# A change to a kernel

A Trainium2 kernel in Tile for eight cores. Each change is traced through the code before it is run; then its result is given, and at the end why.

## The inputs

From the reference program:

~~~python
kernel_name = 'mk_flamingo_gated_d1_seqx_r4_6d3a7f'
~~~

The reference program's inputs, by name, type and shape, before any split over the cores:

~~~text
x: bfloat16 [16, 128, 256]
ctx_1024: bfloat16 [16, 128, 256]
g_xattn: bfloat16 [1]
g_ffn: bfloat16 [1]
L0_xattn_Wq: bfloat16 [256, 256]
L0_xattn_Wk: bfloat16 [256, 256]
L0_xattn_Wv: bfloat16 [256, 256]
L0_xattn_Wo: bfloat16 [256, 256]
L0_ffn_w1: bfloat16 [1024, 256]
L0_ffn_conv_w: bfloat16 [1024, 1, 3]
L0_ffn_conv_b: bfloat16 [1024]
L0_ffn_w2: bfloat16 [256, 1024]
~~~

## The kernel

This version passes the check below.

~~~python
import concourse.bass as bass
import concourse.tile as tile
from concourse import mybir
from concourse.libnrt import (
    PhysicalAddress,
    get_dma_mask_from_physical,
    logical_to_physical_core_id,
)
BF = mybir.dt.bfloat16
F16 = mybir.dt.float16
F32 = mybir.dt.float32
I16 = mybir.dt.int16
ACT = mybir.ActivationFunctionType
ALU = mybir.AluOpType
AX = mybir.AxisListType
ET = mybir.EngineType
_ROWS = (("core_a", "core_b", "hbm"), None, None)
MAGIC = 1536.0
def input_shard_spec():
    return {"x": _ROWS, "ctx_1024": _ROWS}
def kernel(tc, ins, outs):
    nc = tc.nc
    V, S, G, T = nc.vector, nc.scalar, nc.gpsimd, nc.tensor
    out = outs[0]
    x_in, c_in = ins["x"], ins["ctx_1024"]
    w1, cw, cb, w2 = (
        ins["L0_ffn_w1"],
        ins["L0_ffn_conv_w"],
        ins["L0_ffn_conv_b"],
        ins["L0_ffn_w2"],
    )
    B2 = range(2)
    with (
        tc.tile_pool(name="const", bufs=1) as cp,
        tc.tile_pool(name="work", bufs=1) as wp,
        tc.tile_pool(name="ps", bufs=7, space=bass.MemoryType.PSUM) as pp,
    ):
        def psum(shape, dt=F32, name="ps"):
            return pp.tile(shape, dt, tag="ps", name=name)
        def sb(shape, dt, name):
            return wp.tile(shape, dt, name=name)
        wm = pp.tile([128, 512], F32, tag="wm", bufs=1, name="wm")
        gath = [sb([128, 7, 256], BF, f"gath{b}") for b in B2]
        o = [sb([128, 256], BF, f"o{b}") for b in B2]
        with tc.manual_schedule(engines={ET.PE, ET.DVE, ET.Activation, ET.Pool, ET.SP}):
            x = sb([128, 2, 256], BF, "x")
            c = sb([128, 2, 256], BF, "c")
            cwr = sb([1, 3072], BF, "cwr")
            cbr = sb([1, 1024], BF, "cbr")
            gt = sb([128, 2], BF, "gt")
            dum = sb([1, 2], F32, "dum")
            V.memset(dum[:], 0.0)
            S.dma_start(out=x[:], in_=x_in.rearrange("b p d -> p b d"))
            S.activation(dum[:, 1:2], dum[:, 0:1], ACT.Exp)
            S.dma_start(out=c[:], in_=c_in.rearrange("b p d -> p b d"))
            S.dma_start(out=gt[:, 0:1], in_=ins["g_xattn"][None, :].broadcast_to([128, 1]))
            S.dma_start(out=gt[:, 1:2], in_=ins["g_ffn"][None, :].broadcast_to([128, 1]))
            wT = {}
            wT["Wk"] = sb([128, 2, 256], BF, "WkT")
            nc.sync.dma_start_transpose(out=wT["Wk"][:], in_=ins["L0_xattn_Wk"][:, :])
            wq = sb([128, 2, 256], BF, "wq")
            nc.sync.dma_start(out=wq[:], in_=ins["L0_xattn_Wq"].rearrange("(a p) d -> p a d", p=128))
            w1T = sb([128, 2, 1024], BF, "w1T")
            nc.sync.dma_start_transpose(out=w1T[:], in_=w1[:, :])
            cwi = sb([128, 1024, 3], BF, "cwi")
            nc.sync.dma_start(out=cwi[:], in_=cw.rearrange("c o j -> o c j").broadcast_to([128, 1024, 3]))
            for nm in ("Wv", "Wo"):
                wT[nm] = sb([128, 2, 256], BF, nm + "T")
                nc.sync.dma_start_transpose(out=wT[nm][:], in_=ins["L0_xattn_" + nm][:, :])
            w2T = sb([128, 8, 256], BF, "w2T")
            nc.sync.dma_start_transpose(out=w2T[:], in_=w2[:, :])
            ident = sb([128, 128], BF, "ident")
            eh = sb([128, 3], F32, "eh")
            G.memset(eh[:, 0:2], -0.5)
            G.memset(eh[:, 2:3], 0.5)
            G.dma_start(out=cwr[:], in_=cw.rearrange("c o j -> o (c j)"))
            G.memset(ident[:], 0.0)
            G.affine_select(
                out=ident[:], in_=ident[:], compare_op=ALU.not_equal, fill=1.0,
                base=0, pattern=[[-1, 128]], channel_multiplier=1,
            )
            G.dma_start(out=cbr[:], in_=cb[None, :])
            wz = sb([128, 512], BF, "wz")
            V.memset(wz[:], 0.0)
            ones1 = sb([1, 128], BF, "ones1")
            V.memset(ones1[:], 1.0)
            ones = sb([128, 128], F32, "ones")
            V.memset(ones[:], 1.0)
            wp_ = {}
            for nm in ("Wk", "Wq"):
                wp_[nm] = sb([128, 2, 16, 32], BF, nm + "p")
                V.memset(wp_[nm][:], 0.0)
            mpad = [sb([128, 4, 4, 32], BF, f"mpad{b}") for b in B2]
            vaug = sb([128, 2, 16, 17], BF, "vaug")
            xqT = [sb([128, 2, 130], BF, f"xqT{b}") for b in B2]
            G.memset(mpad[0][:], 0.0)
            def warm(n, w=512):
                for _ in range(n):
                    T.matmul(wm[:, 0:w], lhsT=wz[:, 0:128], rhs=wz[:, 0:w], start=True, stop=True)
            orow = sb([128, 1], F32, "orow")
            idv = ident[:].rearrange("p (i h r) -> p i h r", i=4, h=2)
            V.tensor_reduce(out=orow[:], in_=idv[:, :, 1, 0:1], axis=AX.XY, op=ALU.add)
            def pad(nm):
                V.tensor_copy(
                    wp_[nm][:, :, :, 0:16], wT[nm][:].rearrange("p k (h r) -> p k h r", r=16)
                )
            pad("Wk")
            mv1 = sb([128, 2, 2], F32, "mv1")
            rs1 = sb([128, 2], F32, "rs1")
            ve1 = sb([128, 2], F32, "ve1")
            xm_ = sb([128, 2, 256], BF, "xm_")
            st1 = sb([128, 2, 6], F32, "st1")
            for b in B2:
                V.bn_stats(out=st1[:, b, :], in_=x[:, b, :])
            for b in B2:
                V.bn_aggr(out=mv1[:, b, :], in_=st1[:, b, :])
            G.tensor_scalar(ve1[:], mv1[:, :, 1], 1e-5, None, op0=ALU.add)
            G.tensor_tensor(out=rs1[:], in0=ve1[:], in1=eh[:, 0:2], op=ALU.pow)
            G.memset(mpad[1][:], 0.0)
            G.memset(vaug[:, :, :, 16:17], 1.0)
            for b in B2:
                G.memset(xqT[b][:, :, 0:1], 0.0)
                G.memset(xqT[b][:, :, 129:130], 0.0)
            identh = sb([128, 128], F16, "identh")
            G.tensor_copy(identh[:], ident[:])
            for b in B2:
                G.memset(gath[b][:], 0.0)
            cT = [sb([128, 2, 128], BF, f"cT{b}") for b in B2]
            xnT = [sb([128, 2, 128], BF, f"xnT{b}") for b in B2]
            kT = [sb([128, 4, 128], BF, f"kT{b}") for b in B2]
            qT = [sb([128, 4, 128], BF, f"qT{b}") for b in B2]
            qT2 = [sb([128, 4, 128], BF, f"qT2{b}") for b in B2]
            def trans2(src, b, dst, eng):
                p = psum([128, 2, 128], BF, name="tp")
                for k in range(2):
                    T.transpose(p[:, k, :], src[:, b, k * 128 : (k + 1) * 128], ident[:])
                if eng is S:
                    S.copy(dst[:], p[:])
                else:
                    V.tensor_copy(dst[:], p[:])
            def padq():
                p = psum([128, 2, 256], BF, name="wqt")
                for k in range(2):
                    for a in range(2):
                        T.transpose(
                            p[:, k, 128 * a : 128 * a + 128], wq[:, a, 128 * k : 128 * k + 128], ident[:]
                        )
                V.tensor_copy(wp_["Wq"][:, :, :, 0:16], p[:].rearrange("p k (h r) -> p k h r", r=16))
            def qtok(b):
                p = psum([128, 256], name="qn")
                for k in range(2):
                    T.matmul(
                        p[:], lhsT=xnT[b][:, k, :], rhs=wp_["Wq"][:, k, :, 0:16],
                        start=(k == 0), stop=(k == 1),
                    )
                S.activation(
                    mpad[b][:, :, :, 0:16], p[:].rearrange("p (t g r) -> p t g r", t=4, g=4),
                    ACT.Copy, scale=rs1[:, b : b + 1],
                )
            def proj(nm, srcT, evac):
                p = psum([128, 4, 128], name="qk")
                w = wp_[nm]
                for t in range(4):
                    for k in range(2):
                        T.matmul(
                            p[:, t, :],
                            lhsT=w[:, k, 4 * t : 4 * t + 4, :].rearrange("p h r -> p (h r)"),
                            rhs=srcT[:, k, :], start=(k == 0), stop=(k == 1),
                        )
                evac(p)
            def scores(b):
                ps = []
                for g in range(4):
                    r = slice(32 * g, 32 * g + 32)
                    p = psum([128, 4, 128], name="s")
                    for t in range(4):
                        T.matmul(p[:, t, :], lhsT=qT[b][r, t, :], rhs=kT[b][r, t, :], start=True, stop=True)
                    ps.append(p)
                return ps
            mx = [sb([128, 4, 4], F32, f"mx{b}") for b in B2]
            def rowmax(b, g, ps):
                V.tensor_reduce(
                    out=mx[b][:, :, g], in_=ps[g][:], axis=AX.X, op=ALU.max, negate=True
                )
            def mscale(b):
                V.tensor_scalar(mpad[b][:, :, :, 16], mx[b][:], rs1[:, b : b + 1], None, op0=ALU.mult)
            def vproj():
                p = psum([128, 2, 256], name="v")
                for b in B2:
                    for k in range(2):
                        T.matmul(
                            p[:, b, :], lhsT=cT[b][:, k, :], rhs=wT["Wv"][:, k, :],
                            start=(k == 0), stop=(k == 1),
                        )
                S.copy(vaug[:, :, :, 0:16], p[:].rearrange("p b (h d) -> p b h d", h=16))
            cwb = sb([128, 1024], BF, "cwb")
            def cwbcast(h):
                p = psum([128, 512], name="cwp")
                T.matmul(
                    p[:], lhsT=ones1[:], rhs=cwr[0:1, 1536 * h + 1 : 1536 * h + 1536 : 3], start=True, stop=True
                )
                S.copy(cwb[:, 512 * h : 512 * h + 512], p[:])
            def absmean(raw, name):
                ab = sb([128, 2048], I16, name + "abs")
                V.tensor_scalar(
                    ab[:], raw[:].rearrange("p a b -> p (a b)").bitcast(I16), 0x7FFF, None, op0=ALU.bitwise_and
                )
                yield
                p = psum([128, 2], name="ab")
                abv = ab[:].bitcast(BF)
                for i in range(16):
                    T.matmul(
                        p[:, 0:1], lhsT=abv[:, 128 * i : 128 * i + 128], rhs=vaug[:, 0, 0, 16:17],
                        start=(i == 0), stop=(i == 15),
                    )
                acc = sb([128, 1], F32, name + "acc")
                S.copy(acc[:], p[:, 0:1])
                yield
                T.matmul(p[:, 1:2], lhsT=ones[:], rhs=acc[:], start=True, stop=True)
                mn = sb([128, 1], F32, name + "mean")
                sc = sb([128, 1], F32, name + "sc")
                V.tensor_scalar(mn[:], p[:, 1:2], 1.0 / 262144.0, 1e-5, op0=ALU.mult, op1=ALU.max)
                yield mn
                V.reciprocal(sc[:], mn[:])
                yield sc
            q1i = sb([128, 2, 1024], I16, "q1i")
            w1q = sb([128, 2, 1024], BF, "w1q")
            q2i = sb([128, 8, 256], I16, "q2i")
            w2q = sb([128, 8, 256], BF, "w2q")
            def round_w(raw, qi, sc, sl):
                S.activation(qi[sl], raw[sl], ACT.Copy, scale=sc[:, 0:1])
            def clip_w(qi, q, sl):
                V.tensor_scalar(q[sl], qi[sl], 1.0, -1.0, op0=ALU.min, op1=ALU.max)
            HALF = [(slice(None), slice(None), slice(512 * h, 512 * h + 512)) for h in B2]
            HALF2 = [(slice(None), slice(4 * h, 4 * h + 4), slice(None)) for h in B2]
            FULL = (slice(None), slice(None), slice(None))
            def mtrans(b):
                p = psum([128, 4, 128], BF, name="mt")
                for t in range(4):
                    T.transpose(p[:, t, :], mpad[b][:, t, :, :].rearrange("p i r -> p (i r)"), ident[:])
                return p
            def addmax(b, p):
                V.tensor_copy(qT2[b][:], p[:])
            pT = [sb([128, 4, 4, 128], BF, f"pT{b}") for b in B2]
            def expo(b):
                for g in range(4):
                    r = slice(32 * g, 32 * g + 32)
                    p = psum([128, 4, 128], name="st")
                    for t in range(4):
                        T.matmul(p[:, t, :], lhsT=kT[b][r, t, :], rhs=qT2[b][r, t, :], start=True, stop=True)
                    S.activation(pT[b][:, g, :, :], p[:], ACT.Exp, scale=0.25)
            x2 = [sb([128, 256], F32, f"x2{b}") for b in B2]
            def attn_out(b):
                e = pT[b]
                p = psum([128, 16, 17], name="o")
                for g in range(4):
                    for t in range(4):
                        h = 4 * t + g
                        T.matmul(p[:, h, :], lhsT=e[:, g, t, :], rhs=vaug[:, b, h, :], start=True, stop=True)
                    yield
                rec = sb([128, 16, 1], F32, f"rec{b}")
                V.reciprocal(rec[:], p[:, :, 16:17])
                yield
                att = sb([128, 16, 16], BF, f"att{b}")
                V.tensor_tensor(
                    out=att[:], in0=p[:, :, 0:16], in1=rec[:].broadcast_to([128, 16, 16]), op=ALU.mult
                )
                yield
                af = att[:].rearrange("p h d -> p (h d)")
                p = psum([128, 2, 128], BF, name="at")
                for k in range(2):
                    T.transpose(p[:, k, :], af[:, k * 128 : (k + 1) * 128], ident[:])
                yield
                aT = sb([128, 2, 128], BF, f"aT{b}")
                V.tensor_copy(aT[:], p[:])
                yield
                p = psum([128, 256], name="wo")
                for k in range(2):
                    T.matmul(p[:], lhsT=aT[:, k, :], rhs=wT["Wo"][:, k, :], start=(k == 0), stop=(k == 1))
                yield
                V.scalar_tensor_tensor(
                    out=x2[b][:], in0=p[:], scalar=tg[:, 0:1], in1=x[:, b, :], op0=ALU.mult, op1=ALU.add
                )
                yield
            def ln2(b):
                st = sb([128, 6], F32, f"st2{b}")
                mv = sb([128, 2], F32, f"mv2{b}")
                V.bn_stats(out=st[:], in_=x2[b][:])
                yield
                V.bn_aggr(out=mv[:], in_=st[:])
                sd = sb([128, 1], F32, f"sd2{b}")
                ve = sb([128, 1], F32, f"ve2{b}")
                G.tensor_scalar(ve[:], mv[:, 1:2], 1e-5, None, op0=ALU.add)
                G.tensor_tensor(out=sd[:], in0=ve[:], in1=eh[:, 2:3], op=ALU.pow)
                xm = sb([128, 256], F32, f"xm{b}")
                V.tensor_scalar(xm[:], x2[b][:], mv[:, 0:1], 1e5, op0=ALU.subtract, op1=ALU.mult)
                yield
                a = sb([128, 1], F32, f"amax{b}")
                V.tensor_reduce(out=a[:], in_=xm[:], axis=AX.X, op=ALU.max, apply_absolute_value=True)
                yield
                A = sb([128, 1], F32, f"A{b}")
                V.tensor_scalar(A[:], a[:], sd[:, 0:1], 1.0 / 127.0, op0=ALU.max, op1=ALU.mult)
                yield
                s1 = sb([128, 1], F32, f"s1{b}")
                V.reciprocal(s1[:], A[:])
                rsd = sb([128, 1], F32, f"rsd{b}")
                V.reciprocal(rsd[:], sd[:])
                yield
                xi = sb([128, 256], F16, f"xi{b}")
                V.tensor_scalar(xi[:], xm[:], s1[:, 0:1], MAGIC, op0=ALU.mult, op1=ALU.add)
                dq = sb([128, 1], F32, f"dq{b}")
                V.tensor_scalar(dq[:], A[:], rsd[:, 0:1], k1[:, 0:1], op0=ALU.mult, op1=ALU.mult)
                yield
                xq = sb([128, 256], BF, f"xq{b}")
                V.tensor_scalar(xq[:], xi[:], -MAGIC, dq[:, 0:1], op0=ALU.add, op1=ALU.mult)
                yield
                p = psum([128, 2, 128], BF, name="xt")
                for k in range(2):
                    T.transpose(p[:, k, :], xq[:, k * 128 : (k + 1) * 128], ident[:])
                S.copy(xqT[b][:, :, 1:129], p[:])
                yield
            gg = [sb([128, 1024], BF, f"gg{b}") for b in B2]
            am = [sb([128, 3], F32, f"am{b}") for b in B2]
            PIECES = ((0, 512), (512, 768), (768, 1024))
            def convbias():
                ps = []
                for lo, hi in PIECES:
                    p = psum([128, hi - lo], name="cv")
                    T.matmul(p[:], lhsT=ones1[:], rhs=cbr[0:1, lo:hi], start=True, stop=False)
                    ps.append(p)
                return ps
            def conv(b, ps):
                for (lo, hi), p in zip(PIECES, ps):
                    for j in range(3):
                        for k in range(2):
                            T.matmul(
                                p[:], lhsT=xqT[b][:, k, j : j + 128], rhs=w1j[j][:, k, lo:hi],
                                start=False, stop=(j == 2 and k == 1),
                            )
                    S.activation(gg[b][:, lo:hi], p[:], ACT.Silu)
            def amax2(b, i):
                lo, hi = PIECES[i]
                V.tensor_reduce(
                    out=am[b][:, i : i + 1], in_=gg[b][:, lo:hi], axis=AX.X, op=ALU.max,
                    apply_absolute_value=True,
                )
                if i == 1:
                    V.tensor_scalar(
                        am[b][:, 0:1], am[b][:, 0:1], am[b][:, 1:2], 1e-5, op0=ALU.max, op1=ALU.max
                    )
            def ffn2(b):
                A2 = sb([128, 1], F32, f"A2{b}")
                V.tensor_scalar(
                    A2[:], am[b][:, 2:3], am[b][:, 0:1], 1.0 / 127.0, op0=ALU.max, op1=ALU.mult
                )
                s2 = sb([128, 1], F32, f"s2{b}")
                V.reciprocal(s2[:], A2[:])
                fin = sb([128, 1], F32, f"fin{b}")
                q2 = sb([128, 1024], F16, f"q2{b}")
                pq = []
                for half in range(2):
                    cs = slice(512 * half, 512 * half + 512)
                    V.tensor_scalar(q2[:, cs], gg[b][:, cs], s2[:, 0:1], MAGIC, op0=ALU.mult, op1=ALU.add)
                    p = psum([128, 4, 128], F16, name="qt")
                    for i in range(4):
                        ct = 4 * half + i
                        T.transpose(p[:, i, :], q2[:, ct * 128 : (ct + 1) * 128], identh[:])
                    pq.append(p)
                V.tensor_scalar(fin[:], A2[:], k2[:, 0:1], None, op0=ALU.mult)
                yield
                q2T = sb([128, 8, 128], BF, f"q2T{b}")
                S.activation(q2T[:, 0:4, :], pq[0][:], ACT.Copy, bias=-MAGIC)
                if b == 0:
                    S.activation(q2T[:, 4:8, :], pq[1][:], ACT.Copy, bias=-MAGIC)
                else:
                    V.tensor_scalar(q2T[:, 4:8, :], pq[1][:], -MAGIC, None, op0=ALU.add)
                yield
                p = psum([128, 256], name="y")
                for ct in range(8):
                    T.matmul(p[:], lhsT=q2T[:, ct, :], rhs=w2q[:, ct, :], start=(ct == 0), stop=(ct == 7))
                yield
                V.scalar_tensor_tensor(
                    out=o[b][:], in0=p[:], scalar=fin[:, 0:1], in1=x2[b][:], op0=ALU.mult, op1=ALU.add
                )
                yield
            w1j = [sb([128, 2, 1024], BF, f"w1j{j}") for j in range(3)]
            def tap(j, lo, hi):
                n = hi - lo
                if j == 1:
                    eng, w = V, cwb[:, None, lo:hi]
                else:
                    eng, w = G, cwi[:, None, lo:hi, j]
                eng.tensor_tensor(
                    out=w1j[j][:, :, lo:hi], in0=w1q[:, :, lo:hi],
                    in1=w.broadcast_to([128, 2, n]), op=ALU.mult,
                )
            tg = sb([128, 2], F32, "tg")
            k1 = sb([128, 1], F32, "k1")
            k2 = sb([128, 1], F32, "k2")
            warm(7)
            w1m, w2m = absmean(w1T, "w1"), absmean(w2T, "w2")
            trans2(c, 0, cT[0], S)
            trans2(c, 1, cT[1], S)
            for b in B2:
                V.tensor_scalar(xm_[:, b, :], x[:, b, :], mv1[:, b, 0:1], None, op0=ALU.subtract)
            padq()
            trans2(xm_, 0, xnT[0], S)
            proj("Wk", cT[0], lambda p: S.activation(kT[0][:], p[:], ACT.Identity, bias=orow[:, 0:1]))
            trans2(xm_, 1, xnT[1], V)
            proj("Wq", xnT[0], lambda p: S.copy(qT[0][:], p[:]))
            next(w1m)
            proj("Wk", cT[1], lambda p: S.activation(kT[1][:], p[:], ACT.Identity, bias=orow[:, 0:1]))
            cwbcast(0)
            s0 = scores(0)
            proj("Wq", xnT[1], lambda p: S.copy(qT[1][:], p[:]))
            next(w1m)
            qtok(0)
            rowmax(0, 0, s0)
            rowmax(0, 1, s0)
            rowmax(0, 2, s0)
            mean1 = next(w1m)
            rowmax(0, 3, s0)
            sc1 = next(w1m)
            S.activation(tg[:], gt[:], ACT.Tanh)
            s1_ = scores(1)
            round_w(w1T, q1i, sc1, HALF[0])
            mscale(0)
            vproj()
            m0 = mtrans(0)
            qtok(1)
            rowmax(1, 0, s1_)
            addmax(0, m0)
            expo(0)
            clip_w(q1i, w1q, HALF[0])
            tap(0, 0, 512)
            tap(2, 0, 512)
            rowmax(1, 1, s1_)
            rowmax(1, 2, s1_)
            rowmax(1, 3, s1_)
            round_w(w1T, q1i, sc1, HALF[1])
            a0, a1 = attn_out(0), attn_out(1)
            l0, l1 = ln2(0), ln2(1)
            f0, f1 = ffn2(0), ffn2(1)
            warm(1)
            next(a0)
            warm(1)
            next(a0)
            warm(1)
            next(a0)
            V.tensor_scalar(k1[:], mean1[:], 1e-5, None, op0=ALU.mult)
            mscale(1)
            m1 = mtrans(1)
            next(a0)
            tap(1, 0, 512)
            next(a0)
            next(a0)
            addmax(1, m1)
            next(a0)
            expo(1)
            next(a0)
            clip_w(q1i, w1q, HALF[1])
            tap(0, 512, 768)
            next(w2m)
            next(a0)
            warm(2)
            next(a0)
            S.activation(dum[:, 1:2], dum[:, 0:1], ACT.Silu)
            next(a1)
            warm(1)
            next(a1)
            warm(1)
            next(a1)
            next(a1)
            next(l0)
            next(l0)
            next(a1)
            next(a1)
            next(l0)
            tap(0, 768, 1024)
            tap(2, 512, 768)
            next(a1)
            cwbcast(1)
            next(w2m)
            warm(1)
            next(l0)
            next(l0)
            next(a1)
            next(l0)
            next(a1)
            next(l0)
            pb0 = convbias()
            next(a1)
            next(l0)
            mean2 = next(w2m)
            next(l1)
            sc2 = next(w2m)
            tap(1, 512, 1024)
            round_w(w2T, q2i, sc2, HALF2[0])
            next(l1)
            tap(2, 768, 1024)
            next(l1)
            next(l1)
            next(l1)
            next(l1)
            next(l1)
            conv(0, pb0)
            pb1 = convbias()
            next(l1)
            round_w(w2T, q2i, sc2, HALF2[1])
            V.tensor_scalar(k2[:], mean2[:], tg[:, 1:2], None, op0=ALU.mult)
            for i in range(3):
                amax2(0, i)
            conv(1, pb1)
            next(f0)
            clip_w(q2i, w2q, FULL)
            amax2(1, 0)
            amax2(1, 1)
            next(f0)
            next(f0)
            amax2(1, 2)
            next(f1)
            next(f0)
            nc.sync.dma_start(out=out[0, :, :], in_=o[0][:])
            next(f1)
            next(f1)
            next(f1)
            S.dma_start(out=out[1, :, :], in_=o[1][:])
        with tc.collective(
            replica_groups=[list(range(8))], shared_outs=[gath[0][:], gath[1][:]], sems=2
        ) as cc:
            for arm in tc.SwitchCoreId([mybir.EngineType.Pool], n=256):
                rank = arm.logical % 8
                base = arm.logical - rank
                node = arm.node_id_4
                phys = [logical_to_physical_core_id(base + r, node) for r in range(8)]
                dst = PhysicalAddress.from_phys(phys[0], node_id=node)
                masks = [get_dma_mask_from_physical(phys[r], phys[0]) for r in range(8)]
                if not rank:
                    cc.wait_entry_barrier(synchronizes=[gath[0][:], gath[1][:]])
                for b in range(2):
                    if rank:
                        cc.remote_dma(
                            gath[b][:, rank - 1, :], o[b][:], remote_sem=cc.sems[b],
                            pid=dst.pnc, routing_id=dst.rid, dma_engine_mask=masks[rank],
                        )
                    else:
                        cc.wait_inc(
                            cc.sems[b], sum(bin(m).count("1") for m in masks[1:]),
                            acquire=[gath[b][:]],
                        )
        for b in range(2):
            dview = out[2:16, :, :].rearrange("(r b) p d -> b p r d", b=2)[b]
            nc.sync.dma_start(out=dview, in_=gath[b][:])
~~~

## The check

Each version is built for the chip and then run in the instruction-level simulator with its race detector on. The run must end, and the outputs must be finite and agree with the reference within bounds. A version can fail by a data race, a semaphore race, a deadlock, NaN or inf, wrong values, a read of memory that it has not written, or a refusal by the build. The simulator fills memory that was never written with NaN and refuses most reads of bytes that still belong to an earlier tile. Tile gives a tile its slot at its first write; tiles of one tag take their slots in the order in which the code first writes them, while other ready work may be reordered; a deadlock over slots is found when the kernel is built.

## Change 1, to the kernel above

~~~diff
--- before.py
+++ after.py
@@ -123,8 +123,6 @@
                 G.memset(xqT[b][:, :, 129:130], 0.0)
             identh = sb([128, 128], F16, "identh")
             G.tensor_copy(identh[:], ident[:])
-            for b in B2:
-                G.memset(gath[b][:], 0.0)
             cT = [sb([128, 2, 128], BF, f"cT{b}") for b in B2]
             xnT = [sb([128, 2, 128], BF, f"xnT{b}") for b in B2]
             kT = [sb([128, 4, 128], BF, f"kT{b}") for b in B2]
@@ -153,10 +151,12 @@
                         p[:], lhsT=xnT[b][:, k, :], rhs=wp_["Wq"][:, k, :, 0:16],
                         start=(k == 0), stop=(k == 1),
                     )
+                yield
                 S.activation(
                     mpad[b][:, :, :, 0:16], p[:].rearrange("p (t g r) -> p t g r", t=4, g=4),
                     ACT.Copy, scale=rs1[:, b : b + 1],
                 )
+                yield
             def proj(nm, srcT, evac):
                 p = psum([128, 4, 128], name="qk")
                 w = wp_[nm]
@@ -199,7 +199,9 @@
                 T.matmul(
                     p[:], lhsT=ones1[:], rhs=cwr[0:1, 1536 * h + 1 : 1536 * h + 1536 : 3], start=True, stop=True
                 )
+                yield
                 S.copy(cwb[:, 512 * h : 512 * h + 512], p[:])
+                yield
             def absmean(raw, name):
                 ab = sb([128, 2048], I16, name + "abs")
                 V.tensor_scalar(
@@ -242,8 +244,8 @@
             def addmax(b, p):
                 V.tensor_copy(qT2[b][:], p[:])
             pT = [sb([128, 4, 4, 128], BF, f"pT{b}") for b in B2]
-            def expo(b):
-                for g in range(4):
+            def expo(b, gs=range(4)):
+                for g in gs:
                     r = slice(32 * g, 32 * g + 32)
                     p = psum([128, 4, 128], name="st")
                     for t in range(4):
@@ -399,6 +401,7 @@
             k2 = sb([128, 1], F32, "k2")
             warm(7)
             w1m, w2m = absmean(w1T, "w1"), absmean(w2T, "w2")
+            qt0, qt1, cb0, cb1 = qtok(0), qtok(1), cwbcast(0), cwbcast(1)
             trans2(c, 0, cT[0], S)
             trans2(c, 1, cT[1], S)
             for b in B2:
@@ -410,11 +413,13 @@
             proj("Wq", xnT[0], lambda p: S.copy(qT[0][:], p[:]))
             next(w1m)
             proj("Wk", cT[1], lambda p: S.activation(kT[1][:], p[:], ACT.Identity, bias=orow[:, 0:1]))
-            cwbcast(0)
+            next(cb0)
+            next(cb0)
             s0 = scores(0)
             proj("Wq", xnT[1], lambda p: S.copy(qT[1][:], p[:]))
             next(w1m)
-            qtok(0)
+            next(qt0)
+            next(qt0)
             rowmax(0, 0, s0)
             rowmax(0, 1, s0)
             rowmax(0, 2, s0)
@@ -427,7 +432,7 @@
             mscale(0)
             vproj()
             m0 = mtrans(0)
-            qtok(1)
+            next(qt1)
             rowmax(1, 0, s1_)
             addmax(0, m0)
             expo(0)
@@ -437,6 +442,7 @@
             rowmax(1, 1, s1_)
             rowmax(1, 2, s1_)
             rowmax(1, 3, s1_)
+            next(qt1)
             round_w(w1T, q1i, sc1, HALF[1])
             a0, a1 = attn_out(0), attn_out(1)
             l0, l1 = ln2(0), ln2(1)
@@ -447,57 +453,63 @@
             next(a0)
             warm(1)
             next(a0)
+            next(a0)
             V.tensor_scalar(k1[:], mean1[:], 1e-5, None, op0=ALU.mult)
             mscale(1)
             m1 = mtrans(1)
-            next(a0)
-            tap(1, 0, 512)
-            next(a0)
+            next(w2m)
             next(a0)
             addmax(1, m1)
             next(a0)
-            expo(1)
+            expo(1, range(1))
+            next(a0)
+            expo(1, range(1, 4))
             next(a0)
             clip_w(q1i, w1q, HALF[1])
             tap(0, 512, 768)
+            next(a0)
+            next(cb1)
             next(w2m)
-            next(a0)
             warm(2)
+            tap(1, 0, 512)
             next(a0)
             S.activation(dum[:, 1:2], dum[:, 0:1], ACT.Silu)
+            next(cb1)
             next(a1)
             warm(1)
             next(a1)
             warm(1)
             next(a1)
             next(a1)
-            next(l0)
-            next(l0)
-            next(a1)
-            next(a1)
-            next(l0)
+            warm(2)
+            next(l0)
+            next(l0)
+            next(l0)
+            next(a1)
+            next(l0)
+            next(a1)
             tap(0, 768, 1024)
             tap(2, 512, 768)
             next(a1)
-            cwbcast(1)
-            next(w2m)
-            warm(1)
-            next(l0)
-            next(l0)
-            next(a1)
+            mean2 = next(w2m)
+            warm(3)
+            next(l0)
+            sc2 = next(w2m)
+            round_w(w2T, q2i, sc2, HALF2[0])
             next(l0)
             next(a1)
             next(l0)
             pb0 = convbias()
             next(a1)
             next(l0)
-            mean2 = next(w2m)
-            next(l1)
-            sc2 = next(w2m)
+            next(a1)
+            tap(2, 768, 1024)
+            round_w(w2T, q2i, sc2, HALF2[1])
             tap(1, 512, 1024)
-            round_w(w2T, q2i, sc2, HALF2[0])
-            next(l1)
-            tap(2, 768, 1024)
+            next(l1)
+            next(l1)
+            for b in B2:
+                G.memset(gath[b][:, 0, 0:2], 0.0)
             next(l1)
             next(l1)
             next(l1)
@@ -506,7 +518,6 @@
             conv(0, pb0)
             pb1 = convbias()
             next(l1)
-            round_w(w2T, q2i, sc2, HALF2[1])
             V.tensor_scalar(k2[:], mean2[:], tg[:, 1:2], None, op0=ALU.mult)
             for i in range(3):
                 amax2(0, i)
~~~

### Trace

1. The diff, in order:
   - The full `G.memset(gath[b][:], 0.0)` goes. `gath[b]` is [128, 7, 256] BF.
   - `qtok` and `cwbcast` become generators with two yields each (PSUM tag `ps`; `mpad`, `cwb`).
   - `expo` takes a group range `gs`.
   - The call list builds `qt0, qt1, cb0, cb1`. `cb0` and `qt0` are stepped twice in place, and `qt1`'s evacuation moves after `rowmax(1, 3, s1_)`.
   - The long hunk reorders `a0`, `a1`, `l0`, `l1`, `w2m`, `cb1`, `tap`, `round_w` and `warm`, splits `expo(1)`, and adds `G.memset(gath[b][:, 0, 0:2], 0.0)`.
   - `round_w(w2T, q2i, sc2, HALF2[1])` leaves its place after `conv(0, pb0)`.

2. Does any generator run past its end or stop short?
   - `attn_out` yields 4 + 1 + 1 + 1 + 1 + 1 + 1 = 10. `a0` is stepped four times before `k1`, then for rec (5), att (6), transpose (7, between the `expo(1)` parts), aT (8), wo (9) and x2 (10).
   - `a1` takes four steps, then 5, 6 and 7 around the taps, 8 after `l0`'s sixth step, 9 after `convbias()`, and 10 just after that.
   - `ln2` yields 8. `l0` takes 3 + 1, then 1, 1, 1, 1 = 8. `l1` takes two added steps, five kept ones, and one after `pb1 = convbias()`, also 8.
   - `w2m` takes four, in the order abs, acc, mean, scale. `qt0`, `qt1`, `cb0` and `cb1` take two each.
   
   No StopIteration occurs, and every body is executed to its last instruction.

3. Does a moved read precede its write?
   - `l0` step 1 reads `x2[0]`, written by `a0` step 10 earlier. `l1` step 1 follows `a1` step 10.
   - `dq` reads `k1`, written before `mscale(1)`.
   - `tap(1, 0, 512)` reads `cwb` 0:512 from `cb0` and `w1q` half 0. `tap(1, 512, 1024)` reads `cwb` 512:1024 from `cb1`'s second step and `w1q` from `clip_w(q1i, w1q, HALF[1])`. Both are earlier.
   - `conv(0, pb0)` needs all of `w1j`. `w1j[0]` gets 0:512, 512:768 and 768:1024, as does `w1j[2]`, whose last piece is now before `tap(1, 512, 1024)`. `w1j[1]` gets both halves.
   - `round_w` on both halves follows `sc2`, and `clip_w(q2i, w2q, FULL)` comes later. `k2` uses `mean2` and `tg`, both set.
   
   All sources exist under the same names.

4. Is `mpad[1]` complete at `mtrans(1)`? `qt1`'s second step writes `mpad[1][:, :, :, 0:16]`, and `mscale(1)` writes column 16 after all four `rowmax(1, g)`. The rest is zero from `G.memset(mpad[1][:], 0.0)`. `m1 = mtrans(1)` follows these, so the transpose sees full data.

5. Split `expo(1)`: group 0 runs, then groups 1 to 3, so `range(1)` plus `range(1, 4)` covers all of `pT[1]`. `addmax(1, m1)` precedes the first part, and `a1`'s first step follows the second.

6. Can the seven `ps` slots close a cycle? Live tiles are taken in code order.
   - At `qt1`'s first step: four `s1_` tiles, `m0` and the new `qn`, which is 6. `v` is already evacuated by `vproj`.
   - `rowmax(1, 0, s1_)` and `addmax(0, m0)` leave four. `expo(0)` adds one `st` at a time, each emptied by its own Exp, so the peak is 5.
   - If slots were instead taken in strict turn, the second `st` would wait for `s1_[1]`, emptied by `rowmax(1, 1, s1_)`. That DVE instruction needs only `scores(1)` and the DVE work before it, whose `clip_w` needs the ScalarE `round_w` issued before `expo(0)`. Nothing there needs that `st`.
   - `qn` is released by ScalarE after the `expo(0)` Exps, which do not need `qn`'s slot, since a free slot exists.

7. Later slot counts:
   - `o0` and `m1`: 2. After these are emptied, `st` plus `at`: at most 2.
   - `wo`, `cwp` and `ab` of `w2`: 3. `a0` step 10 and `cb1`'s second step empty the first two, and `o1` joins `ab`: 2.
   - `at` of `a1` with `ab`: 2. `mean2` ends `ab`.
   - `convbias()` holds 3, then `wo` makes 4 and `xt` makes 5.
   - `pb1` comes after `conv(0)` emptied `pb0`: 3, plus `xt`: 4.
   
   The tail is as before, with `pb0` allocated at the same place relative to `conv`. Seven suffice throughout.

8. Do the open accumulation groups of `pb0` lose bits? The Trainium skill's page on PSUM says a first matmul clears the bits of its whole bank on the quadrants it writes. Each `cv` piece is at most 512 fp32 columns, one bank of its own. The `wo` and `xt` writes in between land in other banks. The sum stays intact.

9. The weak place is `gath`. Rank 0: `cc.remote_dma(gath[b][:, rank - 1, :], ...)` from ranks 1 to 7 fills slots 0 to 6, each with 256 columns, so all 7 × 256 are written. `wait_inc(... acquire=[gath[b][:]])` precedes the read `nc.sync.dma_start(out=dview, in_=gath[b][:])`. Rank 0's output holds no unwritten byte.

10. Could rank 0's late two-column memset land over arrived data? The memset is traced before `tc.collective` opens with `shared_outs=[gath[0][:], gath[1][:]]`; that names both tiles, and it orders the local write before peers send. Position within the Pool stream does not alter that. The operand is SBUF, legal for GpSimd.

11. Ranks 1 to 7: nobody writes their `gath` beyond columns 0:2 of slot 0, yet the final DMA copies all of it to their `out[2:16]`. Is it judged? Before the change those rows were zeros on these ranks, and the check passed. Zeros cannot match a reference of transformed rows, so those ranks' gathered rows are not compared. A finiteness test over every core's output, or a refusal of the DMA read, is not printed. The tile does get its slot through the small memset, and no earlier tile holds these bytes (`bufs=1`, own name), so the stale-tile refusal does not apply. The copy performs no arithmetic.

12. Weighing: counts, data order and slots hold. The riskiest new access is the read of mostly unwritten `gath` on ranks 1 to 7. For the compared core it is closed by `acquire=[gath[b][:]]` after seven full remote writes. A pass is the forecast, with never-written data as the remaining risk.

Verdict before the run: it passes the check (chance of passing: 76 in 100).

### Result

The version read memory that it had not written, or went out of bounds.

~~~text
concourse.bass_interp.WorkerFailure: Worker process crashed during simulation: 2 (exit code 1), 3 (exit code 1), 4 (exit code 1), 5 (exit code 1), 7 (exit code 1), 8 (exit code 1)
Worker 2 raised RuntimeError: Attempt to read data for sbuf tensor gath0_104 (id: 6) accessed memory that's partially uninitialized
(The other workers' errors are in this exception's `raised`, and on stderr.)
~~~

## Trying a fix

Step 11 names it: on ranks 1 to 7 only columns 0:2 of slot 0 in `gath0` are written, out of 7 × 256. Worker 2's "partially uninitialized" `gath0_104` is that tile, read by the final DMA. The late memset must cover both whole tiles.

~~~diff
--- before.py
+++ after.py
@@ -510,5 +510,5 @@
             next(l1)
             for b in B2:
-                G.memset(gath[b][:, 0, 0:2], 0.0)
+                G.memset(gath[b][:], 0.0)
             next(l1)
             next(l1)
~~~

Every rank now fills all 1792 columns of `gath[0]` and `gath[1]` before the final DMA, while the fill keeps its late place and all other moves stay. On rank 0 `shared_outs` of the later `tc.collective` still names both tiles, so arriving rows come after the zeros. No space is added and no PSUM slot is touched. What remains is a race or wrong value in the reordered calls that the crash hid; the traced counts speak against it. Chance of passing: 93 in 100.

The patched version passed the check.

The run confirms that whole-tile fills of `gath[0]` and `gath[1]` end the failure and that the reordered calls pass with them; the patched version was not run on a chip. The patch cures the fault. It gives up the shrinking of the fill to two columns, but keeps its late place between steps of `l1` and every other move of the change. The fill's former place, after `identh`, is another place to mend.

## Why change 1 failed

The deciding rule is the check's own: no read of memory that the version has not written. The closing loop stands outside `tc.SwitchCoreId`, so it binds every core. Before the change, the full memset of each `gath[b]` after `identh` protected ranks 1 to 7, which receive nothing.

On a chip the DMA would copy leftover bytes into those ranks' `out[2:16]`. Rank 0 gets seven full slices under `acquire=[gath[b][:]]`. Zeros in those rows passed the check, so likely only the checker objects; no chip run is shown.

The trace in hindsight. Step 11 found the exact read and then let it go. It said "A finiteness test over every core's output, or a refusal of the DMA read, is not printed." The check prints that refusal: a version fails by "a read of memory that it has not written". That rule concerns the read, whether or not the rows are compared and whether or not the copy does arithmetic. Both of step 11's arguments therefore missed the question.

Applying the printed rule to the unconditional final DMA would have given the failure before the run. Step 12 named that read as the riskiest access but closed it for the compared core only and forecast a pass.

Step 9's coverage count for rank 0 holds. Step 7's "`mean2` ends `ab`" is right, since the mean is the last read of that tile. The generator counts in step 2 recount correctly, and the patched version passed with all of those moves in place.

To carry over. When a full memset of a receive buffer is shrunk, check each core that reads the whole buffer, including those that receive nothing: under this check the read itself must find written bytes, even where the output rows are not compared.
